# Output bias of the last layer as three bf16 rows, split on VectorE and added by a K=3 bf16 matmul

A Trainium2 kernel in raw Bass, reviewed for correctness before it was run.

## The reference

~~~python
import numpy as np
import jax
import jax.numpy as jnp
def _softmax(x, axis=-1):
    return jax.nn.softmax(x, axis=axis)
def _gelu(x):
    return jax.nn.gelu(x, approximate=True)
def _silu(x):
    return jax.nn.silu(x)
def _sigmoid(x):
    return jax.nn.sigmoid(x)
def _layernorm(x, axis=-1, eps=1e-05):
    m = jnp.mean(x, axis=axis, keepdims=True)
    v = jnp.var(x, axis=axis, keepdims=True)
    return (x - m) / jnp.sqrt(v + eps)
def _scatter_add(tgt, idx, src, axis=0):
    return tgt.at[idx].add(src)
def _segment_sum(src, seg, n):
    return jax.ops.segment_sum(src, seg, n)
kernel_name = 'mk_gnn_preln_d1_gnn_r8_57709c'
def setup_inputs(seed: int=0):
    np.random.seed(seed)
    _w = jnp.asarray
    def _rec_inputs():
        import jax
        import jax.numpy as jnp
        _gk = jax.random.key(seed)
        x = -0.0003713 + 1 * jax.random.normal(jax.random.fold_in(_gk, 1), (12500, 128), jnp.float32)
        src = jax.random.randint(jax.random.fold_in(_gk, 2), (200000,), 0, 12500, jnp.int32)
        dst = jax.random.randint(jax.random.fold_in(_gk, 3), (200000,), 0, 12500, jnp.int32)
        _o = jnp.argsort(dst, stable=True)
        src = src[_o]
        dst = dst[_o]
        return (x, src, dst)
    x, src, dst = _rec_inputs()
    def _L0_gnn_setup():
        import jax, jax.numpy as jnp
        import numpy as np
        N, E, D, H = (12500, 75000, 128, 512)
        key = jax.random.key(seed)
        ks = jax.random.split(key, 9)
        s = 0.05
        return {'z': jax.random.normal(ks[0], (N, D), dtype=jnp.float32), 'edge_index': jax.random.randint(ks[1], (2, E), 0, N, dtype=jnp.int64), 'Wg': jax.random.normal(ks[2], (D, D), dtype=jnp.float32) * s, 'Ws': jax.random.normal(ks[3], (D, D), dtype=jnp.float32) * s, 'bg': jnp.zeros((D,), dtype=jnp.float32), 'W1': jax.random.normal(ks[4], (D, H), dtype=jnp.float32) * s, 'b1': jnp.zeros((H,), dtype=jnp.float32), 'W2': jax.random.normal(ks[5], (H, H), dtype=jnp.float32) * s, 'b2': jnp.zeros((H,), dtype=jnp.float32), 'W3': jax.random.normal(ks[6], (H, D), dtype=jnp.float32) * s, 'b3': jnp.zeros((D,), dtype=jnp.float32)}
    _L0_gnn_all = _L0_gnn_setup()
    _L0_gnn_in = {k: v for k, v in _L0_gnn_all.items() if k in ('Wg', 'Ws', 'bg', 'W1', 'b1', 'W2', 'b2', 'W3', 'b3')}
    del _L0_gnn_all
    return {'x': x, 'src': src, 'dst': dst, 'L0_gnn_Wg': _L0_gnn_in['Wg'], 'L0_gnn_Ws': _L0_gnn_in['Ws'], 'L0_gnn_bg': _L0_gnn_in['bg'], 'L0_gnn_W1': _L0_gnn_in['W1'], 'L0_gnn_b1': _L0_gnn_in['b1'], 'L0_gnn_W2': _L0_gnn_in['W2'], 'L0_gnn_b2': _L0_gnn_in['b2'], 'L0_gnn_W3': _L0_gnn_in['W3'], 'L0_gnn_b3': _L0_gnn_in['b3']}
def reference(x, src, dst, L0_gnn_Wg, L0_gnn_Ws, L0_gnn_bg, L0_gnn_W1, L0_gnn_b1, L0_gnn_W2, L0_gnn_b2, L0_gnn_W3, L0_gnn_b3):
    import jax
    import jax.numpy as jnp
    def _L0_gnn_ref(z, edge_index, Wg, Ws, bg, W1, b1, W2, b2, W3, b3):
        import jax, jax.numpy as jnp
        import numpy as np
        N, E, D, H = (12500, 75000, 128, 512)
        src, dst = (edge_index[0], edge_index[1])
        n = z.shape[0]
        msgs = z[src]
        agg = jax.ops.segment_sum(msgs, dst, num_segments=n)
        deg = jax.ops.segment_sum(jnp.ones((src.shape[0],), z.dtype), dst, num_segments=n)
        agg = agg / jnp.maximum(deg, 1.0)[:, None]
        h = jax.nn.relu(agg @ Wg + z @ Ws + bg)
        h = jnp.tanh(h @ W1 + b1)
        h = jnp.tanh(h @ W2 + b2)
        return h @ W3 + b3
    edge_index = jnp.stack([src, dst])
    h = jnp.maximum(_layernorm(x, axis=-1), 0.0)
    x = x + _L0_gnn_ref(h, edge_index, L0_gnn_Wg, L0_gnn_Ws, L0_gnn_bg, L0_gnn_W1, L0_gnn_b1, L0_gnn_W2, L0_gnn_b2, L0_gnn_W3, L0_gnn_b3)
    return x
_drawn_inputs = setup_inputs
def setup_inputs(seed=0):
    import zlib
    import numpy as np
    out = dict(_drawn_inputs(seed))
    spreads = {'L0_gnn_bg': (0.0, 0.1),
     'L0_gnn_b1': (0.0, 0.1),
     'L0_gnn_b2': (0.0, 0.1),
     'L0_gnn_b3': (0.0, 0.1)}
    factors = {}
    for name, (base, spread) in spreads.items():
        noise = np.random.default_rng([zlib.crc32(name.encode()), seed]).standard_normal(out[name].shape)
        drawn = base * np.exp(spread * noise) if base else spread * noise
        out[name] = jnp.asarray(drawn.astype(out[name].dtype))
    for name, factor in factors.items():
        out[name] = (out[name] * factor).astype(out[name].dtype)
    return out
~~~

## The kernel before

This version passed the check below.

Parts that the change does not touch are left out, as marked.

~~~python
from contextlib import ExitStack
import numpy as np
import concourse.bass as bass
from concourse import mybir
ALU = mybir.AluOpType
ACT = mybir.ActivationFunctionType
AX = mybir.AxisListType
F32 = mybir.dt.float32
F16 = mybir.dt.float16
BF16 = mybir.dt.bfloat16
I32 = mybir.dt.int32
P = 128
ROWS = 16
DVE_ROWS = 4
GT = 8
RG = 8
RING = RG * GT
RW = 258
RAWG = 8
OWN = 4
BLK = 256
SUB = 128
W = 19
REACH = 21
PB = 34
UT = 36
UCH = 4
CT = UT // UCH
PIECE = 6
WIDEST = 7
WSLOTS = 4
PAIRS_BETWEEN = (3, 3, 3, 3, 3, 3, 2, 2)
ARENA = 29268
RAW_AT = 264
SCALE = 1024.0
EPS = 1e-5
RAW_STEPS = ((0, 1, 2), (1, 2, 3, 4), (3, 4, 5, 6), (5, 6, 7), (7,))
RAW_PAIRS = [(s, g) for s, groups in enumerate(RAW_STEPS) for g in groups]
MIXED_TILES = {3: 4, 4: W}
# ... lines 40 to 45 left out
def gnn_program(nc, x, src, dst, Wg, Ws, bg, W1, b1, W2, b2, W3, b3, out):
    N, D = x.shape
    E = src.shape[0]
    H = W1.shape[1]
    HC = H // P
    NT = BLK // P
    TILES = -(-E // P)
    BLOCKS = -(-N // BLK)
    SUBS = BLOCKS * NT
    UNITS = BLOCKS - PB
    STEPS = PB * NT
    GROUPS = 2 * STEPS + 1
    BODIES = STEPS // 4
    CHUNK = P * ROWS
    CHUNKS = N // CHUNK
    REST = N - CHUNKS * CHUNK
    RP, RR = REST // 2, 2
    TC = CHUNKS + 1
    IC = -(-TILES // P)
    FULLQ = (E // P) - (IC - 1) * P
    ODD = E % P
    TB = -(-IC // 4)
    RAWT = RAWG * GT
    OFF = 2 * N
    FIRST = len(RAW_STEPS)
    MEAN_BUFS = 4
    HI = 8 * CHUNKS + 1
    PAIRS = -(-HI // 2)
    PIECES = [(a, a + PIECE if a + WIDEST < HI else HI) for a in range(0, HI - 1, PIECE)]
    NP = len(PIECES)
    UT0 = PB * BLK * E // (N * P) - 20
    UC = IC * P - UT0
# ... lines 78 to 81 left out
    assert 8 * GROUPS - W == 16 * (STEPS - 1) - 16 + REACH
    def window_first(s):
        return 16 * s - 16
    def seq(m):
        return m if m < 5 else 3 * ((m + 1) // 2) - 4 if m % 2 else 3 * (m // 2) - 2
    LAST_UNIT, LAST_POOL = BLOCKS - 2, BLOCKS - 1
    with ExitStack() as ctx:
        def sb(name, shape, dt):
            return ctx.enter_context(nc.sbuf_tensor(name, shape, dt))
        def sem(name):
            return ctx.enter_context(nc.semaphore(name))
        table = nc.dram_tensor("h_table", (N, 2 * D), F16, kind="Internal").ap()
        codes_dram = nc.dram_tensor("unit_codes", (HI, P), F16, kind="Internal").ap()
        wg = sb("wg", [P, D], F32)
        ws = sb("ws", [P, D], F32)
        w1 = sb("w1", [P, H], F32)
        w2 = sb("w2", [P, HC, H], F32)
        w3 = sb("w3", [P, HC, D], F32)
        bgc = sb("bgc", [P, 1], F32)
        b1c = sb("b1c", [P, HC], F32)
        b2c = sb("b2c", [P, HC], F32)
        b3r = sb("b3r", [1, D], F32)
        ident = sb("ident", [P, P], F32)
        ident16 = sb("ident16", [P, P], F16)
        iota = sb("iota", [P, BLK], F32)
        ones32 = sb("ones32", [1, P], F32)
        ones16 = sb("ones16", [P, P], F16)
        ones_col = sb("ones_col", [P, 1], F32)
        threshold = sb("threshold", [P, 1], F32)
        base_tab = sb("base_tab", [P, SUBS], F32)
        first_row = sb("first_row", [1, SUBS], F32)
        iota16 = sb("iota16", [P, P], F16)
        node16 = sb("node16", [P, BLK], F16)
        code_ptr = sb("code_ptr", [P, 2], F32)
        before16 = sb("before16", [P, P], F16)
        upto16 = sb("upto16", [P, P], F16)
        eps = sb("eps", [P, 1], F32)
        primed = sb("primed", [P, 1], F32)
        dense = sb("dense", [P, (2 * HC + 3) * BLK + NT * D], F32)
        ring = sb("ring", [P, RING * RW], F16)
        ring_tiles = ring[:].rearrange("p (t w) -> p t w", w=RW)
        STAGED = 2 * IC * P
        stage = ring[:, 0:2 * STAGED].bitcast(I32).rearrange("p (k c e) -> p k c e", k=2, c=IC)
# ... lines 125 to 156 left out
        A_LB = HI * RW
        GW = UT + 1
        A_SCAN = A_LB + HI * GW
        A_PAY = A_SCAN + HI * GW
        A_OHR = A_PAY + 2 * UT * HI
        A_W = A_OHR + 2 * CT * P
# ... lines 163 to 175 left out
        SPLIT = 2 * UC
        split = [arena[:, k * SPLIT:(k + 1) * SPLIT].bitcast(I32) for k in range(8)]
        A_EARLY = 2 * RAWG * GT * D
# ... lines 179 to 192 left out
        ODD_SLOT, UNIT_SLOT, EVEN_SLOT = range(3)
# ... lines 194 to 200 left out
        banks = ctx.enter_context(nc.psum_tensor("banks", [P, 8, 512], F32))
# ... lines 202 to 206 left out
        pre_ps = banks[:, 3, :]
        out_ps = banks[:, 2, 0:BLK].rearrange("p (t d) -> p t d", t=NT)
        l1_ps = banks[:, 3, 0:BLK]
        l2_ps = [banks[:, 4 + c // 2, (c % 2) * BLK:(c % 2 + 1) * BLK] for c in range(HC)]
# ... lines 211 to 224 left out
        gen_count_ps = banks[:, 1, 0:BLK]
        weights_in = sem("weights_in")
        raw_idx_in = sem("raw_idx_in")
        raw_dst_in = sem("raw_dst_in")
# ... lines 229 to 249 left out
        x_in = [sem(f"x_in{s}") for s in range(TC)]
        raw_in = [sem(f"raw_in{s}") for s in range(RAWG)]
        stats_done = sem("stats_done")
        moments_done = sem("moments_done")
        sdev_ready = sem("sdev_ready")
        scale_done = sem("scale_done")
        shift_ready = sem("shift_ready")
        scaled = sem("scaled")
        dve_scaled = sem("dve_scaled")
        high_ready = sem("high_ready")
        pair_ready = sem("pair_ready")
        table_in = [sem(f"table_in{s}") for s in range(2)]
        idx_ready = sem("idx_ready")
        issuing = sem("issuing")
        dve_passed = sem("dve_passed")
        gathered = [sem(f"gathered{s}") for s in range(RG)]
        raw_rel_held = sem("raw_rel_held")
        raw_onehot_ready = sem("raw_onehot_ready")
        raw_seg_done = sem("raw_seg_done")
        rel_held = sem("rel_held")
        base_made = sem("base_made")
        split_done = sem("split_done")
        unit_placed = sem("unit_placed")
        hits_ready = sem("hits_ready")
        group_count_ready = sem("group_count_ready")
        carry_done = sem("carry_done")
        carry_taken = sem("carry_taken")
        oh_pay_ready = sem("oh_pay_ready")
        scanned = sem("scanned")
        picked_ready = sem("picked_ready")
        rank_ready = sem("rank_ready")
        oh_rank_ready = sem("oh_rank_ready")
        q_done = sem("q_done")
        q_ready = sem("q_ready")
        qd_held = sem("qd_held")
        qT_done = sem("qT_done")
        qlT_ready = sem("qlT_ready")
        codes_out = sem("codes_out")
        codes_in = sem("codes_in")
        wide_ready = sem("wide_ready")
        pair_done = sem("pair_done")
        pair_taken = sem("pair_taken")
        sum_done = sem("sum_done")
# ... lines 293 to 380 left out
            return N - m * BLK if isinstance(m, int) and m == BLOCKS - 1 else BLK
        def slot_use(m, n=None):
            if n is not None:
                return UNIT_SLOT, n + 1
            return (ODD_SLOT, (m + 1) // 2) if m % 2 else (EVEN_SLOT, m // 2 + 1)
        def unit_block(n):
            return PB + n
        block = ctx.enter_context(nc.Block())
        @block.sync
        def _(sp):
            sp.dma_start(raw_idx, src[0:RAWT * P].rearrange("(g p j) -> p g j", p=P, j=GT)
                         ).then_inc(raw_idx_in, 16)
            for c in range(CHUNKS):
                sp.dma_start(xin[:, c * ROWS:(c + 1) * ROWS], x_chunk[c]).then_inc(x_in[c], 16)
            sp.dma_start(xin[0:RP, CHUNKS * ROWS:CHUNKS * ROWS + RR], x_rest).then_inc(x_in[CHUNKS], 16)
            for to, frm in ((wg[:], Wg), (ws[:], Ws), (w1[:], W1),
                            (w2[:], W2.rearrange("(k p) n -> p k n", p=P)),
                            (w3[:], W3.rearrange("(k p) n -> p k n", p=P)),
                            (bgc[:], bg.rearrange("(p o) -> p o", o=1)),
                            (b1c[:], b1.rearrange("(c p) -> p c", p=P)),
                            (b2c[:], b2.rearrange("(c p) -> p c", p=P)),
                            (b3r[:], b3.rearrange("(o d) -> o d", o=1))):
                sp.dma_start(to, frm, allow_slow_non_contiguous=frm is not W1).then_inc(weights_in, 16)
            for c in range(TC):
                p, rows, _held = chunk_rows(c)
                sp.wait_ge(pair_ready, c + 1)
                sp.dma_start(t_chunk[c] if c < CHUNKS else t_rest, tab[0:p, c * ROWS:c * ROWS + rows]
                             ).then_inc(table_in[c % 2], 16)
            def parts_of(m):
                parts = block_rows(m) or [(0, BLK)]
                return [(t, n, 16 * NT // len(parts)) for t, n in parts]
            def rows(dram, m, t, n):
                if n == BLK:
                    return dram[bass.ds(m * BLK, BLK), :].rearrange("(t p) d -> p t d", t=NT)
                return dram[m * BLK + t * P:m * BLK + t * P + n, :]
            def held(buf, t, n):
                return buf if n == BLK else buf[0:n, t]
            def load_table(m, slot, tsem):
                for t, n, inc in parts_of(m):
                    sp.dma_start(held(tblk[:, slot], t, n), rows(table, m, t, n)).then_inc(tsem, inc)
            def load_x(m, slot, xsem):
                for t, n, inc in parts_of(m):
                    sp.dma_start(held(xblk[:, slot], t, n), rows(x, m, t, n)).then_inc(xsem, inc)
# ... lines 424 to 475 left out
        def _(pool):
# ... lines 477 to 480 left out
            nc.gpsimd.iota(iota[:], pattern=[[1, BLK]], base=0, channel_multiplier=0,
                           allow_small_or_imprecise_dtypes=True).then_inc(iota_ready, 1)
            pool.wait_ge(ident_ready, 1)
            nc.gpsimd.tensor_copy(ident16[:], ident[:]).then_inc(ident_ready, 1)
            nc.gpsimd.iota(threshold[:], pattern=[[0, 1]], base=0, channel_multiplier=SUB,
                           allow_small_or_imprecise_dtypes=True).then_inc(iota_ready, 1)
            nc.gpsimd.iota(base_tab[:], pattern=[[SUB, SUBS]], base=0, channel_multiplier=0,
                           allow_small_or_imprecise_dtypes=True).then_inc(iota_ready, 1)
            nc.gpsimd.iota(first_row[:], pattern=[[16, SUBS]], base=-15, channel_multiplier=0,
                           allow_small_or_imprecise_dtypes=True).then_inc(iota_ready, 1)
            pool.wait_ge(raw_idx_in, 16)
            for g in range(RAWG):
# ... lines 493 to 527 left out
        def _(pe):
# ... lines 529 to 543 left out
            pe.wait_ge(begun_ready, 1)
            nc.tensor.matmul(begun_ps, begun[:], ident[:], start=True, stop=True).then_inc(begun_turned, 1)
            def raw_segment(s):
                groups = RAW_STEPS[s]
# ... lines 548 to 599 left out
            def carry_groups(n):
                pe.wait_ge(group_count_ready, n + 1)
                nc.tensor.matmul(carry_ps, before16[:], group_count[:, 1:HI + 1], start=True, stop=False)
                nc.tensor.matmul(carry_ps, upto16[:], group_count[:, 0:HI], start=False, stop=True).then_inc(carry_done, 1)
            def place_chunk(n, c):
                if c == 0:
# ... lines 606 to 612 left out
            def turn_codes(n):
                pe.wait_ge(q_ready, n + 1)
                nc.tensor.transpose(qT_ps, q_sb[:], ident[:]).then_inc(qT_done, 1)
            def gather_pairs(n, pairs):
                for pr in pairs:
# ... lines 618 to 620 left out
                    for g in range(2 * pr, min(2 * pr + 2, HI)):
# ... lines 622 to 630 left out
                        for j in range(2):
                            mm = nc.tensor.matmul(to, wide_l[0:rows, piece % WSLOTS, k, j, :], tab[0:rows, 2 * g + j, :],
                                                  start=(j == 0), stop=(j == 1))
                    mm.then_inc(pair_done, 1)
            def sum_unit(n, pieces, last=False):
                for p in pieces:
                    lo, hi = PIECES[p]
# ... lines 638 to 642 left out
                    for g in range(lo, hi):
                        for h in range(NT):
                            mm = nc.tensor.matmul(unit_ps[h][:, 0:2 * D + 1],
                                                  wide[:, (NP + p) % WSLOTS, g - lo, h * P:(h + 1) * P],
                                                  unit_msgs[:, g, 0:2 * D + 1], start=(g == 0), stop=(g == HI - 1))
                    mm.then_inc(sum_done, 1)
            def layer1(m, k, again=False):
                w = width(m)
                pe.wait_ge(pre_ready, k + 1)
                nc.tensor.matmul(l1_ps[:, 0:w], ws[:], hownT[:, 0:w], start=True, stop=False)
                if again:
                    pe.wait_ge(gen_mean_ready, k - BLOCKS + 1)
                nc.tensor.matmul(l1_ps[:, 0:w], wg[:], meanT[:, 0:w], start=False, stop=True).then_inc(l1_done, 1)
            def layer2(m, k):
                w = width(m)
                pe.wait_ge(h1_ready, k + 1)
                for c in range(HC):
                    if c % 2 == 0:
                        at(pe, h3_ready, HC * (k - 1) + c // 2 + 3)
                    mm = nc.tensor.matmul(l2_ps[c][:, 0:w], w1[:, c * P:(c + 1) * P], h1T[:, 0:w],
                                          start=True, stop=True)
                    if c % 2:
                        mm.then_inc(l2_done, 1)
            def layer3(m, k, half=None):
                w = width(m)
                for c in range(HC):
                    for q in range(HC):
                        if half not in (None, 2 * c + q // 2):
                            continue
                        if c == 0 and q % 2 == 0:
                            pe.wait_ge(h2_ready, HC * k + q + 2)
                        if c >= 2 and q == 0:
                            pe.wait_ge(h3_ready, HC * k + c - 1)
                        mm = nc.tensor.matmul(l3_ps[c][:, 0:w], w2[:, q, c * P:(c + 1) * P], h2T[:, q, 0:w],
                                              start=(q == 0), stop=(q == HC - 1))
                        if q == HC - 1:
                            mm.then_inc(l3_done, 1)
            def layer4(k, ts=range(NT)):
                at(pe, oblk_ready, k)
                for t in ts:
                    nc.tensor.matmul(out_ps[:, t], ones32[:], b3r[:], start=True, stop=False)
                    for q in range(HC):
                        if t == 0:
                            pe.wait_ge(h3_ready, HC * k + q + 1)
                        mm = nc.tensor.matmul(out_ps[:, t], h3T[:, q, t * P:(t + 1) * P], w3[:, q],
                                              start=False, stop=(q == HC - 1))
                    if t == NT - 1:
                        mm.then_inc(l4_done, 1)
            def general_sums(m):
                wait_alone(pe, gen_counting, m + 1, pe_passed)
                def sum_tile(t, n):
                    first = isinstance(t, int) and t == 0
                    last = isinstance(t, int) and t == TILES - 1
                    pe.wait_ge(gen_gathered, 16 * (t + 1))
                    pe.wait_ge(gen_onehot, n)
                    to_nodes = onehot[:, 0, 0:NT, :].rearrange("p t w -> p (t w)")
                    for half in range(2):
                        nc.tensor.matmul(gen_sum_ps, ring_tiles[:, 0, half * D:(half + 1) * D], to_nodes,
                                         start=(first and half == 0), stop=(last and half == 1))
                    nc.tensor.matmul(gen_count_ps, ones16[:], to_nodes, start=first, stop=last
                                     ).then_inc(gen_seg, 1)
                over_all_tiles(pe, m, sum_tile)
            def dense_block(m, k):
                pe.wait_ge(pre_ready, k)
                pe.wait_ge(gen_tblk_in, 16 * NT * (k - BLOCKS + 1))
                turn_own(ODD_SLOT).then_inc(pre_turned, 1)
                layer1(m, k, True)
                layer2(m, k)
                layer3(m, k)
# ... lines 712 to 730 left out
            def body(i, unit_before):
# ... lines 732 to 735 left out
                segment(i * 4, 0, newest_of(i, 0))
                gather_beside(a, ka, n, True)
                if unit_before:
                    turn_unit(n - 1, ka + 1)
# ... lines 740 to 745 left out
                    turn_pool(b, kb, 0)
                    layer4(ka + 1)
                else:
                    layer4(ka)
                    segment(i * 4 + 1, 1, newest_of(i, 1), n + 2)
                    turn_pool(b, kb, 0)
                layer1(b, kb)
                segment(i * 4 + 2, 2, newest_of(i, 2))
                layer2(b, kb)
                place_chunk(n + 1, 0)
                place_chunk(n + 1, 1)
                layer3(b, kb)
                segment(i * 4 + 3, 3, newest_of(i, 3))
                place_chunk(n + 1, 2)
                place_chunk(n + 1, 3)
                layer4(kb)
                turn_codes(n + 1)
                sum_unit(n, range(NP))
            pe.wait_ge(dst_turned, TB)
            pe.wait_ge(ident_ready, 2)
            pe.wait_ge(weights_in, 16 * 9)
            for s in range(FIRST):
                raw_segment(s)
            turn_pool(0, 0, 0)
            first_layers(0, 0)
            pe.wait_ge(lead_ready, 1)
            segment(5, 1, newest_of(1, 1))
            last_layers(0, 0)
            turn_pool(1, 1, 1)
            first_layers(1, 1)
            carry_groups(0)
            segment(6, 2, newest_of(1, 2), 1)
            last_layers(1, 1)
            turn_pool(2, 2, 0)
            for c in range(UCH):
                place_chunk(0, c)
            first_layers(2, 2)
            turn_codes(0)
            segment(7, 3, newest_of(1, 3))
            last_layers(2, 2)
            body(2, False)
            with pe.Fori(3, BODIES - 1) as i:
                body(i, True)
            i, n = BODIES - 1, UNITS - 1
            a, ka, ku = PB - 3, seq(PB - 3), seq(PB - 3) + 1
            b, kb = PB - 2, seq(PB - 2)
            turn_pool(a, ka, 1)
            segment(i * 4, 0, newest_of(i, 0))
            gather_beside(a, ka, n, False)
            turn_unit(n - 1, ku)
            layer4(ka)
            layer1(unit_block(n - 1), ku)
            segment(i * 4 + 1, 1, newest_of(i, 1))
            layer2(unit_block(n - 1), ku)
            sum_unit(n, range(WSLOTS), True)
            layer3(unit_block(n - 1), ku)
            sum_unit(n, range(WSLOTS, NP))
# ... lines 803 to 815 left out
            pe.wait_ge(total_ready, 1)
            nc.tensor.matmul(verdict_ps, total[:], ones_col[:], start=True, stop=True).then_inc(verdict_turned, 1)
            layer2(PB - 1, LAST_POOL)
            last_layers(PB - 1, LAST_POOL)
# ... lines 820 to 826 left out
        def _(act):
# ... lines 828 to 881 left out
            for c in range(TC + RAWG):
# ... lines 883 to 889 left out
                if c == TC - 3:
                    take_dst()
            act.wait_ge(weights_in, 16 * 9)
            def take_rows(k):
                act.wait_ge(pre_turned, k + 1)
# ... lines 895 to 992 left out
        def _(dve):
# ... lines 994 to 1015 left out
            def norm_shift(c):
# ... lines 1017 to 1023 left out
                nc.vector.scalar_tensor_tensor(out=shift[0:p, s, 0:rows], in0=moments[0:p, s, 0:rows, 0],
                                               scalar=-1.0, in1=scale[0:p, s, 0:rows],
                                               op0=ALU.mult, op1=ALU.mult).then_inc(shift_ready, 1)
                dve.wait_ge(shift_ready, c + 1)
                if c >= TC:
                    return
                for r in range(dve_rows(c)):
                    ins = nc.vector.tensor_scalar(hval[0:p, s, r, 0:D], held[0:p, r], scale[0:p, s, r:r + 1],
                                                  shift[0:p, s, r:r + 1], ALU.mult, ALU.add)
                ins.then_inc(dve_scaled, 1)
            def norm_low(c):
# ... lines 1035 to 1037 left out
                nc.vector.scalar_tensor_tensor(out=tab[0:p, c * ROWS:c * ROWS + rows, D:2 * D],
                                               in0=hval[0:p, s, 0:rows, 0:D],
                                               scalar=0.0, in1=tab[0:p, c * ROWS:c * ROWS + rows, 0:D],
                                               op0=ALU.max, op1=ALU.subtract).then_inc(pair_ready, 1)
            def take_idx():
                for q in range(TB):
# ... lines 1044 to 1048 left out
                dve.wait_ge(raw_idx_in, 16)
                nc.vector.tensor_copy(idx_all[:, 0:RAWT], raw_idx.rearrange("p g j -> p (g j)"))
                for pair in range(RAWG // 2, RAWG):
                    nc.vector.tensor_copy(idx_slot[:, pair % (RG // 2)], idx_all[:, pair * 2 * GT:(pair + 1) * 2 * GT]
                                          ).then_inc(idx_ready, 1)
            def count_ring():
                dve.wait_ge(turned, 2 * TB)
                nc.vector.memset(ring_tiles[:, :, 2 * D:2 * D + 1], 1.0)
            def make_bases():
                dve.wait_ge(iota_ready, 4)
                nc.vector.tensor_copy(iota16[:], iota[:, 0:P])
                nc.vector.tensor_scalar(node16[:], iota[:], 1.0, None, ALU.add)
                nc.vector.tensor_scalar(code_ptr[:, 0:1], threshold[:], 1.0 / SUB, 1.0, ALU.mult, ALU.add
                                        ).then_inc(base_made, 1)
                dve.wait_ge(base_made, 1)
                nc.vector.tensor_scalar(code_ptr[:, 1:2], code_ptr[:, 0:1], float(P), None, ALU.add)
                nc.vector.memset(group_count[:, 0:1], 0.0)
                nc.vector.tensor_scalar(upto16[:], node16[:, 0:P], code_ptr[:, 0:1], -1.0, ALU.is_ge, ALU.mult)
                nc.vector.tensor_scalar(before16[:], node16[:, 0:P], code_ptr[:, 0:1], None, ALU.is_gt
                                        ).then_inc(base_made, 1)
                dve.wait_ge(base_made, 2)
            def take_windows():
                dve.wait_ge(first_spread, 1)
                dve.wait_ge(iota_ready, 4)
                nc.vector.tensor_scalar(mask, first_ps, threshold[:, 0:1], None, ALU.is_lt).then_inc(mask_ready, 1)
                dve.wait_ge(mask_ready, 1)
                nc.vector.tensor_reduce(begun[:], mask, AX.X, ALU.add).then_inc(begun_ready, 1)
            def take_leads():
                dve.wait_ge(begun_turned, 1)
                nc.vector.tensor_tensor(reach_row[:], begun_ps[:, 0:SUBS], first_row[:], ALU.subtract
                                        ).then_inc(reach_ready, 1)
                nc.vector.tensor_scalar(unit_reach[:], begun_ps[:, STEPS:SUBS:NT], float(1 + UT0), 0.0,
                                        ALU.subtract, ALU.max).then_inc(reach_ready, 1)
                dve.wait_ge(reach_ready, 2)
                nc.vector.tensor_scalar(unit_row[:], unit_reach[:], float(UC - UT), None, ALU.min
                                        ).then_inc(lead_ready, 1)
                nc.vector.tensor_scalar(lead_row[:], reach_row[:], 0.0, float(REACH), ALU.max, ALU.min
                                        ).then_inc(lead_ready, 1)
                dve.wait_ge(lead_ready, 2)
            def split_sources():
                sources = idx_all[:, UT0:UT0 + UC]
                high, row, late, half, tenth, odd, part, code = split
                nc.vector.tensor_scalar(high, sources, 11, 3, ALU.logical_shift_right, ALU.logical_shift_left)
                nc.vector.tensor_scalar(row, sources, 15, 1, ALU.bitwise_and, ALU.logical_shift_right)
                nc.vector.tensor_scalar(late, sources, CHUNKS * CHUNK, 0, ALU.subtract, ALU.max)
                nc.vector.tensor_scalar(odd, sources, 1, 7, ALU.bitwise_and, ALU.logical_shift_left)
                nc.vector.tensor_scalar(part, sources, 4, P - 1, ALU.logical_shift_right, ALU.bitwise_and
# ... lines 1096 to 1098 left out
                nc.vector.tensor_scalar(tenth, late, 4, None, ALU.logical_shift_right)
                nc.vector.tensor_tensor(high, high, row, ALU.add)
                nc.vector.tensor_tensor(code, odd, part, ALU.add).then_inc(split_done, 1)
                dve.wait_ge(split_done, 2)
                nc.vector.tensor_scalar(group_all[:], high, HI - 1, None, ALU.min)
                nc.vector.tensor_tensor(row, half, tenth, ALU.subtract).then_inc(split_done, 1)
                dve.wait_ge(split_done, 3)
                nc.vector.scalar_tensor_tensor(out=code_all[:], in0=code, scalar=1.0, in1=row, op0=ALU.add, op1=ALU.add
                                               ).then_inc(split_done, 1)
                dve.wait_ge(split_done, 4)
            def make_raw_onehot(i):
                s, g = RAW_PAIRS[i]
                b = i % 2
                at(dve, raw_onehot_ready, i - 1)
                nc.vector.tensor_scalar(raw_rel_ps[:, b], dst_all[:, g * GT:(g + 1) * GT], float(SUB * s), None,
                                        ALU.subtract).then_inc(raw_rel_held, 1)
                at(dve, raw_seg_done, i - 1)
                dve.wait_ge(raw_rel_held, i + 1)
                nc.vector.tensor_tensor(raw_onehot[:, b], iota[:, 0:P].unsqueeze(1).to_broadcast([P, GT, P]),
                                        raw_rel_ps[:, b].unsqueeze(2).to_broadcast([P, GT, P]),
                                        ALU.is_equal).then_inc(raw_onehot_ready, 1)
            def spread_onehot(s, q, n, dsts):
                b = q % 2
                at(dve, onehot_ready, s - 4)
                nc.vector.tensor_scalar(rel[:, b, 0:n], dsts, base_tab[:, bass.ds(s, 1)], None, ALU.subtract
                                        ).then_inc(rel_held, 1)
                dve.wait_ge(rel_held, s - 2)
                for j in range(n):
                    ins = nc.vector.tensor_scalar(onehot[:, b, j], iota16[:], rel[:, b, j:j + 1], None, ALU.is_equal)
                ins.then_inc(onehot_ready, 1)
            def make_mixed_onehot(s):
# ... lines 1130 to 1134 left out
            def raw_finish(s):
# ... lines 1136 to 1145 left out
                if s in MIXED_TILES:
                    nc.vector.tensor_tensor(counts[:, s:s + 1], number, raw_count[:], ALU.add).then_inc(weight_ready, 1)
                else:
                    nc.vector.tensor_copy(counts[:, s:s + 1], raw_count[:]).then_inc(weight_ready, 1)
# ... lines 1150 to 1167 left out
                nc.vector.scalar_tensor_tensor(out=mean_rows[:, s % MEAN_BUFS], in0=raw_sum, scalar=sub_share[:, b:b + 1],
                                               in1=both_parts, op0=ALU.mult, op1=ALU.add).then_inc(mean_done, 1)
            def finish(s, q, turned):
                b = q % 2
# ... lines 1172 to 1183 left out
                nc.vector.scalar_tensor_tensor(out=mean_rows[:, q % MEAN_BUFS], in0=low, scalar=sub_share[:, b:b + 1],
                                               in1=high_part[:, b], op0=ALU.mult, op1=ALU.add).then_inc(mean_done, 1)
            def fill_idx(pair, slot):
                nc.vector.tensor_copy(idx_slot[:, slot], idx_all[:, bass.ds(pair * 2 * GT, 2 * GT)]).then_inc(idx_ready, 1)
            def place_edges(n):
# ... lines 1189 to 1198 left out
                dve.wait_ge(unit_placed, 4 * n + 2)
                nc.vector.tensor_tensor(outside[:], place_ps[:, 2], inside[:], ALU.subtract).then_inc(unit_placed, 1)
                dve.wait_ge(unit_placed, 4 * n + 3)
                nc.vector.scalar_tensor_tensor(out=place_ps[:, 0], in0=outside[:], scalar=512.0,
# ... lines 1203 to 1235 left out
            def spread_ranks(n, chunks):
                for c in chunks:
                    at(dve, q_done, UCH * n + max(c - 1, 0))
                    nc.vector.tensor_tensor(oh_rank[:, c % 2], node16[:, 0:P].unsqueeze(1).to_broadcast([P, CT, P]),
                                            rank_ps[:, c * CT:(c + 1) * CT].unsqueeze(2).to_broadcast([P, CT, P]),
                                            ALU.is_equal).then_inc(oh_rank_ready, 1)
            def take_wide(n, p):
                if p < WSLOTS:
# ... lines 1244 to 1302 left out
            def add_residual(k, slot):
                dve.wait_ge(l4_done, k + 1)
                at(dve, out_in, 16 * NT * k)
                nc.vector.tensor_tensor(oblk[:], out_ps, xblk[:, slot], ALU.add).then_inc(oblk_ready, 1)
            def step(s, q, turned, fill=True, ahead=True):
                dve.wait_ge(seg_done, s - 2)
                if fill:
# ... lines 1310 to 1365 left out
            norm_shift(TC + 5)
            make_raw_onehot(4)
            norm_stats(TC + 7)
            norm_shift(TC + 6)
            raw_finish(0)
            make_raw_onehot(5)
            norm_shift(TC + 7)
            for i in range(6, 9):
                make_raw_onehot(i)
            raw_finish(1)
            for i in range(9, 13):
                make_raw_onehot(i)
            raw_finish(2)
            make_raw_onehot(13)
            make_mixed_onehot(3)
            make_raw_onehot(14)
            make_mixed_onehot(4)
            raw_finish(3)
            make_onehot(5, 1)
            raw_finish(4)
            make_onehot(6, 2)
            split_sources()
            nc.vector.memset(unit_msgs[:, :, 2 * D:2 * D + 1], 1.0).then_inc(base_made, 1)
            nc.vector.memset(zero_ps, 0.0).then_inc(base_made, 1)
            dve.wait_ge(base_made, 4)
            step(5, 1, 1)
            residual(0, EVEN_SLOT, 1)
            place_edges(0)
            count_groups(0)
            load_edges(0)
            take_carry(0)
            rank_edges(0)
            spread_ranks(0, range(2))
            step(6, 2, 2)
            residual(1, ODD_SLOT, 1)
            spread_ranks(0, range(2, UCH))
            take_nodes(0)
            step(7, 3, 2)
            residual(2, EVEN_SLOT, 2)
            match_codes(0, range(WSLOTS))
            body(2, False)
            with dve.Fori(3, BODIES - 1) as i:
                body(i, True)
            i, n = BODIES - 1, UNITS - 1
            ka, kb = seq(PB - 3), seq(PB - 2)
# ... lines 1411 to 1418 left out
            residual(ka + 1, UNIT_SLOT, n)
            step(i * 4 + 2, 2, ka + 1, False, False)
            residual(kb, EVEN_SLOT, i + 1)
            step(i * 4 + 3, 3, ka + 1, False, False)
            dve.wait_ge(unit_mean_done, NT * UNITS)
            dve.wait_ge(mean_done, STEPS)
            nc.vector.tensor_reduce(total[:], counts[:], AX.X, ALU.add).then_inc(total_ready, 1)
            residual(LAST_UNIT, UNIT_SLOT, UNITS)
            dve.wait_ge(verdict_turned, 1)
            nc.vector.tensor_scalar(general[:], verdict_ps, float(E), None, ALU.not_equal).then_inc(general_ready, 1)
            residual(LAST_POOL, ODD_SLOT, PB // 2)
            with dve.If(is_general(dve)):
                def spread_tile(t, n):
                    nc.vector.tensor_copy(idx_slot[:, 0, 0:1], idx_all[:, bass.ds(t, 1)]).then_inc(gen_idx_ready, 1)
                    nc.vector.tensor_scalar(onehot[:, 0, 0:NT, :].rearrange("p t w -> p (t w)"), iota[:],
                                            dst_all[:, bass.ds(t, 1)], None, ALU.is_equal
                                            ).then_inc(gen_onehot, 1)
                    wait_alone(dve, gen_seg, n, dve_passed)
                def general_block(m, k):
                    over_all_tiles(dve, m, spread_tile)
                    mean(m, k, gen_sum_ps, gen_count_ps)
                    dve.wait_ge(gen_onehot, (m + 1) * TILES)
                    nc.vector.tensor_scalar(dst_all[:], dst_all[:], float(BLK), None, ALU.subtract
                                            ).then_inc(gen_moved, 1)
                    dve.wait_ge(gen_moved, m + 1)
# ... lines 1444 to 1446 left out
_INS = ['x', 'src', 'dst', 'L0_gnn_Wg', 'L0_gnn_Ws', 'L0_gnn_bg', 'L0_gnn_W1', 'L0_gnn_b1',
        'L0_gnn_W2', 'L0_gnn_b2', 'L0_gnn_W3', 'L0_gnn_b3']
def kernel(**inputs):
    import concourse.bacc as _bacc
    from concourse.bass_utils import run_bass_kernel_spmd as _run
    nc = _bacc.Bacc("TRN2", target_bir_lowering=False, num_devices=1)
    arrays, args = {}, []
    for name in _INS:
        a = np.ascontiguousarray(inputs[name])
        arrays[f"in_{name}_dram"] = a
        args.append(nc.dram_tensor(f"in_{name}_dram", a.shape, mybir.dt.from_np(a.dtype), kind="ExternalInput").ap())
    args.append(nc.dram_tensor("out_0_dram", tuple(inputs['x'].shape), F32, kind="ExternalOutput").ap())
# ... lines 1459 to 1462 left out
~~~

## The change

Each layer-4 accumulation group opens by adding `b3` with an fp32 K=1 matmul. The change replaces it with a bf16 matmul over three partitions, which avoids the fp32 path for the bias. `b3` is loaded onto three partitions, and VectorE peels off three successive bf16 parts whose sum recovers the fp32 value. The mask `which` places part k on row k of `b3_rows`, and `ones3` sums the rows inside the PE, with a new semaphore `b3_split` telling TensorE when the rows are complete.

~~~diff
--- before.py
+++ after.py
@@ -99,9 +99,13 @@
         w3 = sb("w3", [P, HC, D], F32)
         bgc = sb("bgc", [P, 1], F32)
         b1c = sb("b1c", [P, HC], F32)
         b2c = sb("b2c", [P, HC], F32)
-        b3r = sb("b3r", [1, D], F32)
+        b3_left = sb("b3_left", [3, D], F32)
+        b3_part = sb("b3_part", [3, D], BF16)
+        b3_rows = sb("b3_rows", [3, D], BF16)
+        which = sb("which", [3, 3], F32)
+        ones3 = sb("ones3", [3, P], BF16)
         ident = sb("ident", [P, P], F32)
         ident16 = sb("ident16", [P, P], F16)
         iota = sb("iota", [P, BLK], F32)
         ones32 = sb("ones32", [1, P], F32)
@@ -267,8 +271,9 @@
         raw_onehot_ready = sem("raw_onehot_ready")
         raw_seg_done = sem("raw_seg_done")
         rel_held = sem("rel_held")
         base_made = sem("base_made")
+        b3_split = sem("b3_split")
         split_done = sem("split_done")
         unit_placed = sem("unit_placed")
         hits_ready = sem("hits_ready")
         group_count_ready = sem("group_count_ready")
@@ -398,9 +403,9 @@
                             (w3[:], W3.rearrange("(k p) n -> p k n", p=P)),
                             (bgc[:], bg.rearrange("(p o) -> p o", o=1)),
                             (b1c[:], b1.rearrange("(c p) -> p c", p=P)),
                             (b2c[:], b2.rearrange("(c p) -> p c", p=P)),
-                            (b3r[:], b3.rearrange("(o d) -> o d", o=1))):
+                            (b3_left[:], b3.rearrange("(o d) -> o d", o=1).partition_broadcast(3))):
                 sp.dma_start(to, frm, allow_slow_non_contiguous=frm is not W1).then_inc(weights_in, 16)
             for c in range(TC):
                 p, rows, _held = chunk_rows(c)
                 sp.wait_ge(pair_ready, c + 1)
@@ -679,9 +684,9 @@
                             mm.then_inc(l3_done, 1)
             def layer4(k, ts=range(NT)):
                 at(pe, oblk_ready, k)
                 for t in ts:
-                    nc.tensor.matmul(out_ps[:, t], ones32[:], b3r[:], start=True, stop=False)
+                    nc.tensor.matmul(out_ps[:, t], ones3[:], b3_rows[:], start=True, stop=False)
                     for q in range(HC):
                         if t == 0:
                             pe.wait_ge(h3_ready, HC * k + q + 1)
                         mm = nc.tensor.matmul(out_ps[:, t], h3T[:, q, t * P:(t + 1) * P], w3[:, q],
@@ -763,8 +768,9 @@
                 sum_unit(n, range(NP))
             pe.wait_ge(dst_turned, TB)
             pe.wait_ge(ident_ready, 2)
             pe.wait_ge(weights_in, 16 * 9)
+            pe.wait_ge(b3_split, 9)
             for s in range(FIRST):
                 raw_segment(s)
             turn_pool(0, 0, 0)
             first_layers(0, 0)
@@ -1066,8 +1072,24 @@
                 nc.vector.tensor_scalar(upto16[:], node16[:, 0:P], code_ptr[:, 0:1], -1.0, ALU.is_ge, ALU.mult)
                 nc.vector.tensor_scalar(before16[:], node16[:, 0:P], code_ptr[:, 0:1], None, ALU.is_gt
                                         ).then_inc(base_made, 1)
                 dve.wait_ge(base_made, 2)
+            def split_b3():
+                for k in range(3):
+                    nc.vector.tensor_scalar(which[:, k:k + 1], threshold[0:3], float(SUB * k), None, ALU.is_equal)
+                nc.vector.memset(ones3[:], 1.0)
+                nc.vector.memset(b3_rows[:], 0.0).then_inc(b3_split, 1)
+                dve.wait_ge(weights_in, 16 * 9)
+                dve.wait_ge(b3_split, 1)
+                for k in range(3):
+                    nc.vector.tensor_copy(b3_part[:], b3_left[:]).then_inc(b3_split, 1)
+                    dve.wait_ge(b3_split, 3 * k + 2)
+                    nc.vector.scalar_tensor_tensor(out=b3_rows[:], in0=b3_part[:], scalar=which[:, k:k + 1],
+                                                   in1=b3_rows[:], op0=ALU.mult, op1=ALU.add).then_inc(b3_split, 1)
+                    dve.wait_ge(b3_split, 3 * k + 3)
+                    if k < 2:
+                        nc.vector.tensor_tensor(b3_left[:], b3_left[:], b3_part[:], ALU.subtract).then_inc(b3_split, 1)
+                        dve.wait_ge(b3_split, 3 * k + 4)
             def take_windows():
                 dve.wait_ge(first_spread, 1)
                 dve.wait_ge(iota_ready, 4)
                 nc.vector.tensor_scalar(mask, first_ps, threshold[:, 0:1], None, ALU.is_lt).then_inc(mask_ready, 1)
@@ -1383,8 +1405,9 @@
             raw_finish(3)
             make_onehot(5, 1)
             raw_finish(4)
             make_onehot(6, 2)
+            split_b3()
             split_sources()
             nc.vector.memset(unit_msgs[:, :, 2 * D:2 * D + 1], 1.0).then_inc(base_made, 1)
             nc.vector.memset(zero_ps, 0.0).then_inc(base_made, 1)
             dve.wait_ge(base_made, 4)
~~~

## The check

The check is the build for the chip, then a run in the instruction-level simulator with its race detector on. The run must end, and the outputs must be finite and agree with the reference within bounds. The ways it can end:

A. it passes
B. a data race: two accesses to the same memory (SBUF, PSUM or DRAM) that nothing orders, a PSUM bank conflict among them
C. a semaphore race: a wait that different increments can meet, or an increment or clear that is not ordered with a wait and can change what the wait sees
D. deadlock or hang: instructions wait on each other for ever, whether the build finds the cycle, the simulator stops, or the run times out
E. NaN or inf turns up in an output or on the way
F. wrong values: finite, but they differ from the reference by more than the check allows
G. a read of memory that was never written or still holds another tile's data, or an access out of bounds
H. the build refuses the kernel: no space, an operand or instruction that the hardware rules do not allow, or a check of the builder such as low-precision accumulation
I. the chip stops the program with an error

## The review, before the run

**Order between TensorE and VectorE (least trust).** The new wait `pe.wait_ge(b3_split, 9)` stands in the PE prologue, directly before `for s in range(FIRST): raw_segment(s)`. The only producer of `b3_split` is `split_b3()` on VectorE. Its increments are one from the `b3_rows` memset, then copy, combine and subtract for k=0 and k=1, then copy and combine for k=2: 1 + 3 + 3 + 2 = 9. So the wait passes only after the last instruction of `split_b3()`.

On VectorE the call stands after `make_onehot(6, 2)`. Before it come `make_raw_onehot(0..14)`, `raw_finish(0..4)`, both mixed one-hots and `make_onehot(5, 1)`. `make_raw_onehot(i)` contains `at(dve, raw_seg_done, i - 1)`, because `raw_onehot` has two buffers (`b = i % 2`). Already i=2 needs `raw_seg_done >= 1`, and the visible call `make_raw_onehot(4)` needs 3.

`raw_seg_done` reports that a raw one-hot was consumed, which is the work of `raw_segment` on TensorE. `raw_finish(s)` likewise reads `raw_sum`, which those matmuls produce. The bodies of `raw_segment` and `raw_finish` are partly hidden, but no other visible PE code can stand in for them. All five segments are called after the new wait.

The cycle:
- PE stands at `b3_split >= 9` with the count at 0, and no raw segment has been issued.
- DVE stands at `raw_seg_done >= 1`, or at the latest in `raw_finish(0)`, and cannot reach `split_b3()`.

Neither stream can be overtaken. The engines are separate in-order streams meeting only at semaphores, as the Trainium skill's "The Big Picture" page says. This is a raw `nc.Block()` program, so nothing reorders it. No input data changes the outcome. The old prologue waits (`dst_turned`, `ident_ready`, `weights_in`) have producers that do not depend on raw segments. The first use of `b3_rows` is `layer4(0)`, after all raw segments, so the wait is far earlier than needed.

**`b3_split` waits inside VectorE.** The thresholds 3k+2, 3k+3 and 3k+4 match the running counts 2,3,4 / 5,6,7 / 8,9. One engine increments, in order, so there is no semaphore race.

**SBUF hazards.** `b3_left` is written by one DMA, and `dve.wait_ge(weights_in, 16 * 9)` covers all nine loads. The subtract into `b3_left` follows the copy that read it. `b3_part` is overwritten only after the combine and subtract that read it. The writes of `which` and `ones3` precede the memset that increments, on the same engine. `threshold` was awaited through `iota_ready` 4 in `make_bases`.

**Layouts and reads.** All new tiles start at partition 0, and all three rows are written before use. `threshold[0:3]` holds 0, 128, 256, so `which` is an identity. The K=3 operands agree: `ones3` [3,128], `b3_rows` [3,128].

**Numerics.** Three bf16 parts carry about 24 significant bits, and each subtraction is exact. Row k receives only part k, since the other products are zero. Accumulation in PSUM is fp32. The group still begins with `start=True` and covers the same columns, so PSUM flags and banks do not change.

**Build.** Mixed bf16 and fp32 matmuls in one group are separate instructions, each with matching operands. The tiles add roughly 0.8 KB per partition to an already full SBUF, and the hidden allocations prevent an exact sum. `partition_broadcast(3)` on a [1, D] view might give an unexpected shape. These are the remaining build risks.

Chances: A 2%, B 1%, C 1%, D 88%, E 0.5%, F 0.5%, G 1%, H 5%, I 1%.

Forecast: D.

## The result

The version deadlocked.

~~~text
DeadlockException: Deadlock detected!
simulate(): machine quiescent with 6 timeline(s) still parked — deadlock:
  core 0 I-507: parked on SemWait { wait: SyncWait { sync_type: semaphore, id: 150, ant_name: Some("idx_ready"), wait_mode: sem_ge_reg, wait_value: None, wait_reg: Some("Pool_tmp_504") }, receive_overhead_ns: 8 }
  core 0 I-6114: parked on SemWait { wait: SyncWait { sync_type: semaphore, id: 140, ant_name: Some("moments_done"), wait_mode: sem_ge_imm, wait_value: Some(13), wait_reg: None }, receive_overhead_ns: 8 }
  core 0 I-6117: parked on DeviceAcquire { device: Engine { engine: Activation, component: WAIT_STAGE }, role: OTHER, parts: DeviceParts { mask: 65535, mode: 0 } }
  core 0 I-7225: parked on SemWait { wait: SyncWait { sync_type: semaphore, id: 163, ant_name: Some("raw_seg_done"), wait_mode: sem_ge_imm, wait_value: Some(1), wait_reg: None }, receive_overhead_ns: 11 }
  core 0 I-847: parked on SemWait { wait: SyncWait { sync_type: semaphore, id: 166, ant_name: Some("b3_split"), wait_mode: sem_ge_imm, wait_value: Some(9), wait_reg: None }, receive_overhead_ns: 12 }
  core 0 I-92: parked on SemWait { wait: SyncWait { sync_type: semaphore, id: 209, ant_name: Some("pre_turned"), wait_mode: sem_ge_imm, wait_value: Some(1), wait_reg: None }, receive_overhead_ns: 0 }
  Core 0: DVE waits for PE, PE waits for DVE.
  The program has branches, so an instruction said to be still to come may never run.
  Core 0: DVE is stuck at I-7225 (EventSemaphore, just before kernel.py:1139): raw_seg_done (Sem163) is 0 and must be >= 1. PE I-855 (Matmult, kernel.py:560) would add 1, but comes 8 instructions after I-847, where PE is stuck; 14 more instructions would add to it.
  Core 0: PE is stuck at I-847 (EventSemaphore, just before kernel.py:560): b3_split (Sem166) is 0 and must be >= 9. DVE I-7529 (Memset, kernel.py:1080) would add 1, but comes 209 instructions after I-7225, where DVE is stuck; 8 more instructions would add to it.
  Core 0: ACT is stuck at I-6114 (Activation, kernel.py:848): moments_done (Sem140) is 12 and must be >= 13. DVE I-7244 (BNStatsAggregate, kernel.py:1020) would add 1, but comes 17 instructions after I-7225, where DVE is stuck; 2 more instructions would add to it.
  Core 0: SP is stuck at I-92 (DMACopy, kernel.py:425): pre_turned (Sem209) is 0 and must be >= 1. PE I-1035 (Matmult, kernel.py:598) would add 1, but comes 166 instructions after I-847, where PE is stuck; 14 more instructions would add to it.
[cut]
~~~

## The repair

A later version passed the same check. Against the failing version:

~~~diff
--- before.py
+++ after.py
@@ -763,25 +763,25 @@
                 segment(i * 4 + 3, 3, newest_of(i, 3))
                 place_chunk(n + 1, 2)
                 place_chunk(n + 1, 3)
                 layer4(kb)
                 turn_codes(n + 1)
                 sum_unit(n, range(NP))
             pe.wait_ge(dst_turned, TB)
             pe.wait_ge(ident_ready, 2)
             pe.wait_ge(weights_in, 16 * 9)
-            pe.wait_ge(b3_split, 9)
             for s in range(FIRST):
                 raw_segment(s)
             turn_pool(0, 0, 0)
             first_layers(0, 0)
             pe.wait_ge(lead_ready, 1)
             segment(5, 1, newest_of(1, 1))
+            pe.wait_ge(b3_split, 9)
             last_layers(0, 0)
             turn_pool(1, 1, 1)
             first_layers(1, 1)
             carry_groups(0)
             segment(6, 2, newest_of(1, 2), 1)
             last_layers(1, 1)
             turn_pool(2, 2, 0)
             for c in range(UCH):
                 place_chunk(0, c)
~~~

## Which parts matter

Each of these was run through the same check:

- only the part of the repair at lines 772 to 772 (from `pe.wait_ge(b3_split, 9)`) of the failing version: failed with a data race ("RaceCondition: Single-core race (core 0) / READ(b3_rows) without proper synchronization with prior op WRITE(b3_rows) which is DVE instruction #546, but this READ is only synchronized with DVE instructions through #521. / Prior Instruction I-7528 : DVE Memset out=[dt.uint32@b3_rows_set:[[64, 3], [1, 64]]] mode=Const constant=0  update:S[b3_split]++1")
- only the part of the repair at lines 779 to 779 (from `last_layers(0, 0)`) of the failing version: deadlocked, as before

## Why

The fault is the place of one line. `pe.wait_ge(b3_split, 9)` stands in TensorE's prologue, directly before `for s in range(FIRST):` / `raw_segment(s)`. VectorE calls `split_b3()`, the only producer of `b3_split`, after `make_onehot(6, 2)`.

Code order on TensorE: the wait on `b3_split`, then the five raw segments, then block 0's layers. The tool puts the first instruction that would add to `raw_seg_done`, I-855, 8 instructions after the parked I-847. "14 more" follow it, 15 in all. That equals the length of `RAW_PAIRS` (3 + 4 + 4 + 3 + 1), one increment per pair of step and group.

Code order on VectorE: the raw one-hots and the `raw_finish` calls, then `make_onehot(5, 1)`, `raw_finish(4)`, `make_onehot(6, 2)`, and only then `split_b3()`. Inside `make_raw_onehot(i)`, `at(dve, raw_seg_done, i - 1)` guards the reuse of the two buffers picked by `b = i % 2`. The parked wait value is 1, so this is i = 2, the first call that reuses a buffer. By line count, kernel.py:1139 is the `tensor_tensor` that writes `raw_onehot[:, b]`. The first increment of `b3_split`, the memset I-7529 at kernel.py:1080, comes 209 instructions later.

So TensorE waits for VectorE's `split_b3()`, and VectorE, still ahead of `split_b3()`, waits for TensorE's first raw segment. Both semaphores read 0. The count of nine increments is right (1 + 3 + 3 + 2, and the tool says one plus "8 more"), so the value 9 is not the fault.

Two of the other parked engines follow directly from this pair. ScalarE needs `moments_done` 13, which VectorE adds 17 instructions past its stop. Sync needs `pre_turned`, which TensorE adds 166 instructions past its stop. Pool is parked on `idx_ready`; the printed text is cut before it names the producer, though all the shown increments of `idx_ready` are on VectorE.

The repair moves the wait to just before `last_layers(0, 0)`, after the raw segments and `segment(5, 1, newest_of(1, 1))`. What VectorE needs on its way to `split_b3()` is now issued by TensorE before the wait, and the passing run confirms it. Every later layer 4 follows this wait in TensorE's order, so one wait covers them all.

Both halves are needed, and the part runs decide it:
- Deleting the early wait alone ends the deadlock but leaves a data race. The read of `b3_rows` is ordered only behind VectorE instruction #521, while the memset of `b3_rows` is #546. At that read, no wait that TensorE had already passed reached as far as that memset.
- Adding the late wait alone deadlocks as before, because the early wait still blocks the raw segments.

Together they cure the fault rather than silence the check: the dependence that the bias matmul needs stays and is only enforced later. The three-way split, the mask, the tiles, the load and the matmul stay unchanged between the failing and the passing version.

The evidence does not settle whether moving `split_b3()` earlier on VectorE, ahead of its first wait on `raw_seg_done`, would serve as well; that was not run. Nor does it show what gave TensorE its ordering up to #521, since the bodies of `segment` and `last_layers` are left out.

## On a chip

The kernel would hang on a chip too, since the waits are real semaphore waits, TensorE's matmuls and VectorE's instructions stay in program order behind them, and neither count could ever rise; a run on a chip was not made. The Trainium skill's page "Debugging Trainium Hangs" lists an unsatisfiable set of semaphore waits as a usual cause of kernel hangs, which would end in the execution timeout.

## The review in hindsight

The forecast was D and the cause named is the one that the tool reports. The deciding step was to write both engines' code order side by side: the new wait ahead of "All five segments are called after the new wait" on TensorE, and the raw one-hots ahead of `split_b3()` on VectorE. Reading `at(dve, raw_seg_done, i - 1)` with two buffers gave "Already i=2 needs `raw_seg_done >= 1`", which is the exact wait value in the message.

The review also counted the nine increments, and so cleared the threshold and left only the position to blame. Its remark that the first use is `layer4(0)`, "so the wait is far earlier than needed", points to where the repair put the wait. The build risk, given 5%, did not occur: the program reached simulation, and the later version passed with the same tiles and the same `partition_broadcast(3)`. No real flaw in the reasoning shows.

## What to carry to other kernels

When a change adds a semaphore from one engine to another, list what the producing engine must wait for before it reaches the increment, and check that the consuming engine issues its own share of it, and whatever other engines need from it to supply the rest, before the new wait. A correct increment count does not help if the wait stands too early. Check both sides of the wait: that it stands ahead of the first real consumer, and behind everything the producer needs from the waiting engine. Here the prologue was too early and deadlocked, while no wait at all was a data race.
